# A change to a kernel

A Trainium2 kernel in raw Bass. Each change is traced through the code before it is run; then its result is given, and at the end why.

## The inputs

The reference program's inputs, by name, type and shape:

~~~text
x: float32 [2, 2048, 512]
ctx_1024: float32 [2, 77, 512]
L0_attn_W_in: float32 [1552, 512]
L0_attn_conv_w: float32 [1536, 4]
L0_attn_conv_b: float32 [1536]
L0_attn_A_param: float32 [16]
L0_attn_dt_bias: float32 [16]
L0_attn_W_out: float32 [512, 512]
L0_xattn_q_w: float32 [512, 512]
L0_xattn_q_b: float32 [512]
L0_xattn_k_w: float32 [512, 512]
L0_xattn_k_b: float32 [512]
L0_xattn_v_w: float32 [512, 512]
L0_xattn_v_b: float32 [512]
L0_xattn_o_w: float32 [512, 512]
L0_xattn_o_b: float32 [512]
L0_ffn_slot_query: float32 [1, 16, 512]
L0_ffn_d_Wq: float32 [512, 512]
L0_ffn_d_Wk: float32 [512, 512]
L0_ffn_d_Wv: float32 [512, 512]
L0_ffn_d_Wo: float32 [512, 512]
L0_ffn_d_bq: float32 [512]
L0_ffn_d_bk: float32 [512]
L0_ffn_d_bv: float32 [512]
L0_ffn_d_bo: float32 [512]
L0_ffn_c_Wq: float32 [512, 512]
L0_ffn_c_Wk: float32 [512, 512]
L0_ffn_c_Wv: float32 [512, 512]
L0_ffn_c_Wo: float32 [512, 512]
L0_ffn_c_bq: float32 [512]
L0_ffn_c_bk: float32 [512]
L0_ffn_c_bv: float32 [512]
L0_ffn_c_bo: float32 [512]
L0_ffn_e_ln_g: float32 [16, 512]
L0_ffn_e_ln_b: float32 [16, 512]
L0_ffn_e_W1: float32 [16, 512, 2048]
L0_ffn_e_b1: float32 [16, 2048]
L0_ffn_e_Wg: float32 [16, 512, 2048]
L0_ffn_e_bg: float32 [16, 2048]
L0_ffn_e_W2: float32 [16, 2048, 512]
L0_ffn_e_b2: float32 [16, 512]
~~~

## The kernel

This version passes the check below. Parts that the changes do not touch are left out, as marked.

~~~python
from contextlib import ExitStack
import concourse.bass as bass
import concourse.mybir as mybir
F32 = mybir.dt.float32
ALU = mybir.AluOpType
ACT = mybir.ActivationFunctionType
AX = mybir.AxisListType
P = 128
BATCH, SEQ, D = 2, 2048, 512
TOKENS = BATCH * SEQ
TILES = TOKENS // P
CHUNKS = SEQ // P
KC = D // P
HEADS = 16
HD = D // HEADS
HG = P // HD
GROUPS = HEADS // HG
TAPS = 4
HALO = TAPS - 1
CONV = 3 * D
CT = CONV // P
CTX = 77
SLOTS = 16
# ... lines 24 to 30 left out
UNIT = 4096
UNITS = 6
FQ = F // 4
def broadcast(ap, shape):
    return ap.broadcast_to(shape)
BT = 2 * P
BLOCKS = SEQ // BT
PAIRS = ((8, 9), (10, 11), (0, 1), (2, 3), (4, 5), (6, 7))
NP = len(PAIRS)
NX = 2
# ... lines 41 to 48 left out
class Stage:
# ... lines 50 to 58 left out
    def sb(self, name, shape):
        size = 1
        for n in shape[1:]:
            size *= n
        if self.arena is not None and self.used + size <= self.room:
            flat = self.arena[0:shape[0], self.used:self.used + size]
            self.used += size
            return shaped(flat, shape)
        return self.stack.enter_context(self.nc.sbuf_tensor(f"{self.tag}_{name}", shape, F32))
    def banks(self, n=8):
        return [self.stack.enter_context(self.nc.psum_tensor(f"{self.tag}_bank{i}", [P, 512], F32)) for i in range(n)]
    def sem(self, name):
        self.taken.append(self.nc.alloc_semaphore(f"{self.tag}_{name}"))
        return self.taken[-1]
    def sems(self, *names):
        return {n: self.sem(n) for n in names}
# ... lines 75 to 78 left out
    dims = dict(zip(names, shape[1:]))
    return flat.rearrange(f"p ({' '.join(names)}) -> p {' '.join(names)}", **dims)
# ... lines 81 to 91 stand in the diff
def cb_pairs(q):
    return NCB * (q // NP) + max(0, q % NP - NX + 1)
def x_pairs(q):
    return NX * (q // NP) + min(q % NP + 1, NX)
def project_pair(nc, pe, hold, q, bank):
    s, b = hold["mix"], q // NP
    if q % NP == 0:
        pe.wait_ge(hold["xT_in"][b % 2], 16 * (b // 2 + 1))
# ... lines 100 to 102 left out
            last = nc.tensor.matmul(bank[:, i * BT:(i + 1) * BT], hold["win"][:, k, m * P:(m + 1) * P],
                                    hold["xT"][b % 2][:, k, :], start=(k == 0), stop=(k == KC - 1))
    last.then_inc(s["proj_done"], 1)
def take_pair(nc, act, hold, q, bank):
    s, b, taps, convb = hold["mix"], q // NP, hold["taps"], hold["convb"]
    m0 = PAIRS[q % NP][0]
    proj, conv = hold["proj"][b % 2], hold["conv"][b % 2]
    act.wait_ge(s["proj_done"], q + 1)
    if q >= 2 * NP:
        act.wait_ge(s["convCB"], cb_pairs(q - 2 * NP))
        act.wait_ge(s["y_done"], 2 * (b - 2) + 2)
    if b:
        act.wait_ge(s["proj_out"], q - NP + 1)
        nc.scalar.activation(proj[:, m0:m0 + 2, 0:HALO], hold["proj"][(b - 1) % 2][:, m0:m0 + 2, BT:BT + HALO], ACT.Copy).then_inc(s["halo_done"], 1)
    nc.scalar.activation(proj[:, m0:m0 + 2, HALO:], bank[:].rearrange("p (m t) -> p m t", m=2), ACT.Copy).then_inc(s["halo_done"], 1)
    for i in range(2):
        last = nc.scalar.activation(conv[:, m0 + i, :], bank[:, i * BT:(i + 1) * BT], ACT.Identity, bias=convb[:, m0 + i:m0 + i + 1], scale=taps[:, m0 + i, HALO:TAPS])
    last.then_inc(s["proj_out"], 1)
def halo_steps(q):
    return q + 1 + max(0, q + 1 - NP)
def weigh_taps(nc, act, hold, q):
    s, b, taps = hold["mix"], q // NP, hold["taps"]
    m0, n = PAIRS[q % NP][0], x_pairs(q)
    proj, product = hold["proj"][b % 2], hold["product"][(n - 1) % 2]
    act.wait_ge(s["halo_done"], halo_steps(q))
    wait_later(act, s["convX"], n - 2)
    if b == 0:
        act.wait_ge(s["halo_zeros"], 1)
    for k in range(HALO):
        for i in range(2):
            last = nc.scalar.activation(product[:, k, i, :], proj[:, m0 + i, k:k + BT], ACT.Copy, scale=taps[:, m0 + i, k:k + 1])
    last.then_inc(s["prod_done"], 1)
# ... lines 135 to 143 left out
        last = nc.gpsimd.tensor_tensor(conv, conv, product[:, k, :, :], ALU.add)
        last.then_inc(s["convX_step"] if k < HALO - 1 else s["convX"], 1)
def convolve(nc, dve, hold, q):
    s, b, taps = hold["mix"], q // NP, hold["taps"]
# ... lines 148 to 153 left out
    for k in range(HALO):
        if k:
            dve.wait_ge(s["conv_step"], 2 * (n - 1) + k)
        for i in range(2):
            last = nc.vector.scalar_tensor_tensor(conv[:, m0 + i, :], proj[:, m0 + i, k:k + BT], taps[:, m0 + i, k:k + 1],
                                                  conv[:, m0 + i, :], ALU.mult, ALU.add)
        last.then_inc(s["conv_step"] if k < HALO - 1 else s["convCB"], 1)
# ... lines 161 to 167 stand in the diff
        zrelu = st.sb("zrelu", [P, BATCH, 512])
        zexp = zln = zabs
        arow = zrelu
        atok = st.sb("atok", [P, BATCH, CHUNKS, HEADS])
        carry = st.sb("carry", [P, BATCH, CHUNKS, HEADS])
        carry2 = st.sb("carry2", [P, BATCH, CHUNKS, HEADS])
        cum = st.sb("cum", [P, BATCH, CHUNKS, HEADS])
# ... lines 175 to 182 stand in the diff
        rate = st.sb("rate", [P, BATCH, CHUNKS, HEADS])
        rateT = st.sb("rateT", [P, 2 * BATCH, P])
        wv = st.sb("wv", [P, KC, D])
        wq, wkT = hold["q_w"], hold["o_w"]
        ctxT = st.sb("ctxT", [P, KC, BATCH * CTX])
        kb = st.sb("kb", [P, GROUPS])
        qb = st.sb("qb", [P, GROUPS])
        bk = st.sb("bk", [P, GROUPS])
        vb = st.sb("vb", [CTX, D])
        vtok = hold["v"]
        slotT = st.sb("slotT", [P, KC, SLOTS])
        sqbd = st.sb("sqbd", [P, GROUPS, HG, SLOTS])
# ... lines 195 to 205 stand in the diff
            for q in range(QB):
                act.dma_start(bias[HD * q:HD * q + HEADS, :], io["dt_bias"].rearrange("(h o) -> h o", o=1)).then_inc(s["small"], 16)
                act.dma_start(apar[HD * q:HD * q + HEADS, :], io["A_param"].rearrange("(h o) -> h o", o=1)).then_inc(s["small"], 16)
        SMALL_AP = 2 * QB * 16
# ... lines 210 to 244 stand in the diff
                nc.gpsimd.memset(bias[:], 0.0).then_inc(s["zeros"], 1)
                nc.gpsimd.memset(apar[:], 0.0).then_inc(s["zeros"], 1)
                nc.gpsimd.memset(hold["ident"][:], 0.0).then_inc(s["zeros"], 1)
                nc.gpsimd.memset(tri[:], 1.0).then_inc(s["zeros"], 1)
                nc.gpsimd.memset(ones[:], 1.0).then_inc(s["zeros"], 1)
                nc.gpsimd.memset(hold["mask"][:], 0.0).then_inc(s["zeros"], 1)
                pool.wait_ge(s["zeros"], 7)
                nc.gpsimd.affine_select(out=hold["ident"][:], in_=hold["ident"][:], compare_op=ALU.not_equal, fill=1.0, base=0,
                                        pattern=[[-1, P]], channel_multiplier=1).then_inc(s["consts"], 1)
                nc.gpsimd.affine_select(out=tri[:], in_=tri[:], compare_op=ALU.is_ge, fill=0.0, base=0,
                                        pattern=[[1, P]], channel_multiplier=-1).then_inc(s["consts"], 1)
                nc.gpsimd.affine_select(out=hold["mask"][:], in_=hold["mask"][:], compare_op=ALU.is_ge, fill=NEG, base=0,
                                        pattern=[[-1, CTX]], channel_multiplier=1).then_inc(s["consts"], 1)
                nc.gpsimd.memset(sqbd[:], 0.0).then_inc(s["zeros"], 1)
                nc.gpsimd.memset(hold["proj"][0][:, :, 0:HALO], 0.0).then_inc(hold["mix"]["halo_zeros"], 1)
                pool.wait_ge(s["consts"], 2)
                nc.gpsimd.tensor_copy(hold["tri"][:], tri[:]).then_inc(s["consts"], 1)
                for q in range(NX):
# ... lines 263 to 323 stand in the diff
                    for i in range(2):
                        last = nc.tensor.transpose(RATES[:, (2 * b + i) * P:(2 * b + i + 1) * P], rate[:, b, i * 8:(i + 1) * 8, :], hold["ident"][:])
                last.then_inc(s["rates_turned"], 1)
                pe.wait_ge(s["kT_in"], 16)
                pe.wait_ge(s["sq_ready"], 1)
                pe.wait_ge(s["norm_steps"], 1)
# ... lines 330 to 335 left out
                for g in range(GROUPS):
                    half = (g % 2) * HG * SLOTS
                    last = nc.tensor.matmul(KBIAS[half:half + HG * SLOTS, g // 2:g // 2 + 1], sqbd[:, g, :, :], bk[:, g:g + 1],
                                            start=True, stop=True)
                last.then_inc(s["kbias_ready"], 1)
            @block.scalar
# ... lines 342 to 365 stand in the diff
                    act.wait_ge(s["m1_ready"], k + 1)
                    nc.scalar.activation(hold["m1"][:, k, :], M1[k][:, 0:SROWS], ACT.Copy).then_inc(s["m1_done"], 1)
            def running_sums(dve, sums, carry, out, first, before):
                step = first
                for c in range(1, CHUNKS):
                    dve.wait_ge(s["carry_steps"], step)
                    nc.vector.tensor_tensor(carry[:, :, c, :], carry[:, :, c - 1, :],
                                            before.rearrange("p (b c h) -> p b c h", b=BATCH, c=CHUNKS)[:, :, c - 1, :],
                                            ALU.add).then_inc(s["carry_steps"], 1)
                    step += 1
                dve.wait_ge(s["carry_steps"], step)
                return nc.vector.tensor_tensor(out[:], sums.rearrange("p (b c h) -> p b c h", b=BATCH, c=CHUNKS), carry[:], ALU.add)
            @block.vector
            def _(dve):
# ... lines 380 to 385 stand in the diff
                    dve.wait_ge(s["dt_steps"], b + 1)
                    nc.vector.tensor_scalar(arow[:, b, :], arow[:, b, :], apar[:], None, ALU.mult).then_inc(s["a_ready"], 1)
# ... lines 388 to 425 stand in the diff
LN_STEPS = 14
MAGIC = 0x5F3759DF
def norm_factors(nc, dve, sem, first, x, stats):
# ... lines 429 to 432 left out
        last = nc.vector.bn_stats(stats[:, i, 0:6], x[i])
# ... lines 434 to 437 left out
        last = nc.vector.bn_aggr(stats[:, i, 6:8], stats[:, i, 0:6])
    last.then_inc(sem, 1)
    dve.wait_ge(sem, first + 2)
    nc.vector.tensor_tensor(var, var, stats[:, 0:n, 7:8], ALU.add).then_inc(sem, 1)
# ... lines 442 to 444 left out
    nc.vector.tensor_scalar(y.bitcast(INT), y.bitcast(INT), -1.0, float(MAGIC), ALU.mult, ALU.add).then_inc(sem, 1)
# ... lines 446 to 451 left out
        last = nc.vector.scalar_tensor_tensor(y, t, 1.5, y, ALU.add, ALU.mult)
# ... lines 453 to 456 left out
    var, y, t, half = stats[:, 0, 8:9], stats[:, 0, 9:10], stats[:, 0, 10:11], stats[:, 0, 12:13]
# ... lines 458 to 479 left out
        last = nc.vector.tensor_scalar(out[i], x[i], stats[:, i, 6:7], stats[:, i, 9:10], ALU.subtract, ALU.mult)
    return last
def mixer_parts(nc, io, hold, st):
    wout = hold["wout"]
# ... lines 484 to 493 left out
    bank, SC = hold["banks"], hold["score_banks"]
    PROJ, BTURN, XTURN, SCORE = bank[0:2], bank[2], bank[3], [SC[:, i, :] for i in range(4)]
    STATE, Y, OUT, LAST_OUT = BTURN, XTURN, SCORE[0:2], (bank[0][:], bank[3][:])
    s = hold["mix"]
    x_arrived, x1_stored, rate_in, xT_in = st.pair("x_arrived"), st.pair("x1_stored"), st.pair("rate_in"), hold["xT_in"]
# ... lines 499 to 513 left out
    def store(sp, c):
# ... lines 515 to 518 left out
    def project(pe, q):
        if q <= LAST_PAIR:
            project_pair(nc, pe, hold, q, PROJ[q % 2])
# ... lines 522 to 528 left out
                last = nc.tensor.transpose(BTURN[:, g * P:(g + 1) * P], conv[:, 4 + g, at:at + P], hold["ident"][:])
# ... lines 530 to 533 left out
            last = nc.tensor.transpose(XTURN[:, g * P:(g + 1) * P], conv[:, 8 + g, at:at + P], hold["ident"][:])
# ... lines 535 to 572 left out
    def take(act, q):
        if q <= LAST_PAIR:
            take_pair(nc, act, hold, q, PROJ[q % 2])
            if q % NP < NX:
                weigh_taps(nc, act, hold, q)
    def normalise(act, c):
# ... lines 579 to 607 left out
    def residual(dve, c):
# ... lines 609 to 611 left out
        for b in range(BATCH):
            dve.wait_ge(s["out_done"], 2 * c + b + 1)
            nc.vector.tensor_tensor(xr[u][:, b, :], outputs(c)[b], x_in[u][:, b, :], ALU.add).then_inc(s["res_done"], 1)
    def norm(dve, c):
# ... lines 616 to 619 left out
        nc.vector.scalar_tensor_tensor(stats[u][:, :, 11:12], stats[u][:, :, 6:7], -1.0, stats[u][:, :, 9:10], ALU.mult, ALU.mult).then_inc(s["stats_done"], 1)
# ... lines 621 to 626 left out
def fetch_unit(sp, io, dst, arrived, e, unit):
    kind, half = unit // 2, unit % 2
    if kind < 2:
        src = (io["e_W1"], io["e_Wg"])[kind].rearrange("e (p k) f -> e p (k f)", p=P)[bass.ds(e, 1), :, half * UNIT:(half + 1) * UNIT]
        sp.dma_start(dst, src.rearrange("o p f -> (o p) f")).then_inc(arrived, 16)
# ... lines 632 to 638 stand in the diff
        hold["score_banks"] = mt.stack.enter_context(nc.psum_tensor("mix_scores", [P, HG, 512], F32))
        first = mixer_parts(nc, io, hold, mt)
        with Stage(nc, "crs", hold["win"][:].rearrange("p k n -> p (k n)"), KC * CONV) as st:
            cross_rows(nc, io, hold, ring, ring_in, st, first)
def cross_rows(nc, io, hold, ring, ring_in, st, first):
# ... lines 644 to 694 left out
            last = nc.tensor.transpose(TOK[:, k * P:(k + 1) * P], x1[u][:, k * P:(k + 1) * P], hold["ident"][:])
# ... lines 696 to 719 left out
                last = nc.tensor.transpose(SC[0:CTX, g, h * P:(h + 1) * P], pr[:, h * GROUPS + g, :], hold["ident"][:])
# ... lines 721 to 738 left out
    def turn_x2(pe, t, u):
        pe.wait_ge(s["x2_done"], t + 1)
        wait_later(pe, s["z_added"], 2 * t)
        for k in range(KC):
            last = nc.tensor.transpose(TO[:, k * P:(k + 1) * P], x2[u][:, k * P:(k + 1) * P], hold["ident"][:])
        last.then_inc(s["x2_turned"], 1)
    def slot_scores(pe, t, u):
        pe.wait_ge(s["x2T_done"], t + 1)
        wait_later(pe, s["slot_exp"], t)
        for m in range(SM):
            for k in range(KC):
                last = nc.tensor.matmul(SLOT[:, m * P:(m + 1) * P], hold["m1"][:, k, m * P:(m + 1) * P], x2T[u][:, k, :],
                                        start=(k == 0), stop=(k == KC - 1))
        last.then_inc(s["slot_sc"], 1)
# ... lines 753 to 756 left out
            last = nc.tensor.transpose(SLOT[:, SROWS + m * P:SROWS + (m + 1) * P], sp_pr[:, m, :], hold["ident"][:])
# ... lines 758 to 773 left out
    def take_x2T(act, t, u, half):
        act.wait_ge(s["x2_turned"], t + 1)
        wait_later(act, s["slot_sc"], t - 1)
        wait_later(act, x2T_stored[u], 16 * half)
        nc.scalar.activation(x2T[u][:].rearrange("p k t -> p (k t)"), TO[:], ACT.Copy).then_inc(s["x2T_done"], 1)
    def slot_exponents(act, t):
        act.wait_ge(s["slot_shift"], t + 1)
        wait_later(act, s["z_added"], 2 * t)
        wait_later(act, s["slot_sum"], 2 * t)
        nc.scalar.activation(alpha[:], drop[:], ACT.Exp).then_inc(s["slot_alpha"], 1)
        wait_later(act, s["slot_turned"], t)
        for m in range(SM):
            last = nc.scalar.activation(sp_pr[:, m, :], SLOT[:, m * P:(m + 1) * P], ACT.Exp, bias=shift[:, m:m + 1], scale=SCALE,
                                        accum_out=tile_sum[:, m:m + 1])
        last.then_inc(s["slot_exp"], 1)
# ... lines 789 to 806 left out
    def take_scores(dve, t, causal):
        src = scores
        dve.wait_ge(s["sc_done"], t + 1)
        wait_later(dve, s["pr_turned"], HG * t)
        if causal:
            nc.vector.tensor_tensor(probs, src, broadcast(hold["mask"][:].unsqueeze(1).unsqueeze(2), [P, HG, GROUPS, CTX]), ALU.add).then_inc(s["masked"], 1)
            src = probs
            dve.wait_ge(s["masked"], 1 if t == 0 else 2)
        nc.vector.tensor_reduce(top[:].rearrange("p (i h) -> p i h", i=HG), src, AX.X, ALU.max).then_inc(s["top_done"], 1)
        dve.wait_ge(s["top_done"], t + 1)
        nc.vector.tensor_tensor(probs, src, broadcast(top[:].rearrange("p (i h) -> p i h", i=HG).unsqueeze(3), [P, HG, GROUPS, CTX]),
                                ALU.subtract).then_inc(s["shifted"], 1)
# ... lines 819 to 827 left out
        first = 3 * t
# ... lines 829 to 838 left out
    def denominators(dve, t):
        dve.wait_ge(s["exp_done"], t + 1)
        nc.vector.tensor_reduce(den[:], pr[:], AX.X, ALU.add).then_inc(s["den_done"], 1)
        dve.wait_ge(s["den_done"], t + 1)
        wait_later(dve, s["normed"], t)
        nc.vector.reciprocal(rden[:], den[:]).then_inc(s["rden_done"], 1)
# ... lines 845 to 850 left out
    def add_tokens(dve, t, b):
        if isinstance(t, int) and t == 0:
            dve.wait_ge(s["zeros"], 1)
        for m, of in enumerate((TOK, TO)):
            z = hold["z"][:, b, m, :]
            dve.wait_ge(s["z_done"], 2 * t + m + 1)
            nc.vector.scalar_tensor_tensor(z, z, alpha[:, m:m + 1], of[:], ALU.mult, ALU.add).then_inc(s["z_added"], 1)
    def residual(dve, t, u):
# ... lines 859 to 861 left out
        nc.vector.tensor_tensor(xr[:], TO[:], x1b[u][:], ALU.add).then_inc(s["res_done"], 1)
    def norm(dve, t):
        dve.wait_ge(s["res_done"], t + 1)
        norm_column(nc, dve, s["ln_step"], COLUMN_STEPS * t, xr[:], stats).then_inc(s["stats_done"], 1)
    def add_bias(pool, t, u, half):
        pool.wait_ge(x1_in[u], 16 * (half + 1))
        wait_later(pool, s["res_done"], t - 1)
        nc.gpsimd.tensor_tensor(x1b[u][:], x1[u][:], ob[:], ALU.add).then_inc(s["x1b_done"], 1)
    def normalise(pool, t):
        pool.wait_ge(s["rden_done"], t + 1)
        nc.gpsimd.tensor_tensor(pr[:], pr[:], broadcast(rden[:].unsqueeze(2), [P, HEADS, CTX]), ALU.mult).then_inc(s["normed"], 1)
    def tiles(eng, body):
        def alone(*ts):
            for t in ts:
                body(t, t % 2, t // 2, lambda d, t=t: (t + d) // CHUNKS)
        def loop(first, end, b):
# ... lines 878 to 885 stand in the diff
    def before(t, tiles):
        return not isinstance(t, int) or t >= tiles
    def ahead(t, tiles):
        return not isinstance(t, int) or t + tiles <= LAST
    END = CHUNKS - 1
    MAIN = first["last_pair"]
    with nc.Block() as block:
        @block.sync
        def _(sp):
# ... lines 895 to 897 left out
            for c in range(CHUNKS):
# ... lines 899 to 906 left out
                if c == 1:
                    for dst, src in ((hold["q_w"], io["q_w"]), (hold["o_w"], io["o_w"])):
                        sp.dma_start(dst[:], src.rearrange("(k p) n -> p k n", p=P)).then_inc(hold["cross_in"], 16)
                    sp.dma_start(hold["qbias"][:], io["q_b"]).then_inc(hold["cross_in"], 16)
                if c == END - 1:
# ... lines 912 to 916 left out
                    sp.dma_start(ob[:], broadcast(io["o_b"].rearrange("(o n) -> o n", o=1), [P, D])).then_inc(s["ob_in"], 16)
            def step(t, u, half, seq):
                if ahead(t, 2):
                    load(sp, t + 2, u)
# ... lines 921 to 929 stand in the diff
                        sp.dma_start(dst[:], src.rearrange("(k p) n -> p k n", p=P)).then_inc(hold["slot_w_in"], 16)
                if isinstance(t, int) and t in FIRST_UNITS:
                    for unit in FIRST_UNITS[t]:
# ... lines 933 to 940 left out
        def _(pe):
            pe.wait_ge(mix["zeros"], 1)
# ... lines 943 to 959 left out
            first["weigh_steps"](pe, END)
            score(pe, 0, 0)
            queries(pe, 1)
# ... lines 963 to 977 stand in the diff
                if ahead(t, 2):
                    queries(pe, t + 2)
                if before(t, 1):
# ... lines 981 to 987 left out
        def _(act):
            first["take"](act, NP)
            for c in range(END):
                q = 3 * c + NP + 1
                first["take_b"](act, c)
                first["take"](act, q)
                if c:
                    first["normalise"](act, c - 1)
                first["take"](act, q + 1)
                first["take"](act, q + 2)
            take_x1T(act, 0)
            take_x1T(act, 1)
# ... lines 1000 to 1019 stand in the diff
            take_slotsT(act, LAST)
        @block.vector
        def _(dve):
            nc.vector.memset(hold["top"][:], NEG)
            nc.vector.memset(hold["sum"][:], 0.0)
            dve.wait_ge(mix["zeros"], 1)
            def taps(q):
                if q <= MAIN and q % NP >= NX:
                    convolve(nc, dve, hold, q)
            for c in range(END):
                q = 3 * c + NP + 1
                first["weigh_x"](dve, c)
                first["mask_scores"](dve, c)
# ... lines 1033 to 1041 stand in the diff
            first["mask_scores"](dve, END)
            dve.wait_ge(hold["cross_in"], 3 * 16)
            take_queries(dve, 0)
            first["rate_outputs"](dve, END)
            take_scores(dve, 0, True)
# ... lines 1047 to 1069 stand in the diff
            slot_sums(dve, LAST, 1)
            add_tokens(dve, LAST, 1)
        @block.gpsimd
        def _(pool):
            nc.gpsimd.memset(first["state"][:], 0.0).then_inc(mix["zeros"], 1)
# ... lines 1075 to 1080 left out
            def step(t, u, half, seq):
# ... lines 1082 to 1084 left out
                if isinstance(t, int) and t == 0:
                    pool.wait_ge(mix["res_done"], BATCH * CHUNKS)
                    nc.gpsimd.memset(hold["z"][:], 0.0).then_inc(s["zeros"], 1)
# ... lines 1088 to 1090 left out
def experts_stage(nc, io, hold, ring, ring_in):
    with Stage(nc, "exp") as st:
# ... lines 1093 to 1127 left out
        bank = st.banks()
# ... lines 1129 to 1175 left out
                last = nc.tensor.transpose(bank[2][:, i * P:(i + 1) * P], gu[:].rearrange("r (p i) -> r i p", i=4)[:, i, :], hold["ident"][:])
# ... lines 1177 to 1213 left out
        with nc.Block() as block:
# ... lines 1215 to 1312 left out
                    nc.tensor.matmul(out, o[:, k * P:(k + 1) * P], hold["ident"][0:ROWS, 0:ROWS], start=True, stop=False)
# ... lines 1314 to 1364 left out
            def _(dve):
# ... lines 1366 to 1374 left out
                for hh in range(HG):
                    r = slice(hh * HD, (hh + 1) * HD)
                    src = bank[4][r, :].rearrange("p (gb h q) -> p gb h q", h=HG, q=SLOTS)[:, :, hh, :].rearrange("p (g b) q -> p g b q", g=GROUPS)
# ... lines 1378 to 1426 left out
def combine_stage(nc, io, hold):
    with Stage(nc, "cmb") as st:
# ... lines 1429 to 1440 left out
        bank = st.banks()
# ... lines 1442 to 1452 left out
        def store(sp, i, u):
# ... lines 1454 to 1469 left out
                    last = nc.tensor.transpose(bank[2 + u][:, at:at + P], pr[u][:, j, m * P:(m + 1) * P], hold["ident"][:])
# ... lines 1471 to 1478 left out
        def take_scores(dve, i, u, b):
            dve.wait_ge(s["sc_done"], i + 1)
            wait_later(dve, s["shifted"], i - 1)
            nc.vector.scalar_tensor_tensor(sc[u][:], bank[u][:].rearrange("p (t r) -> p t r", t=T2), SCALE,
                                           broadcast(hold["kb2"][:, b, :, :].rearrange("p g r -> p (g r)").unsqueeze(1), [P, T2, SROWS]),
                                           ALU.mult, ALU.add).then_inc(s["sc_out"], 1)
            dve.wait_ge(s["sc_out"], i + 1)
            nc.vector.tensor_reduce(top[u][:], sc[u][:].rearrange("p t (h q) -> p (t h) q", q=SLOTS), AX.X, ALU.max).then_inc(s["top_done"], 1)
        def denominators(dve, i, u):
            dve.wait_ge(s["exp_done"], i + 1)
            nc.vector.tensor_reduce(den[:], pr[u][:].rearrange("p t (h q) -> p (t h) q", q=SLOTS), AX.X, ALU.add).then_inc(s["den_done"], 1)
            dve.wait_ge(s["den_done"], i + 1)
            wait_later(dve, s["normed"], i - 1)
            nc.vector.reciprocal(rden[u][:], den[:]).then_inc(s["rden_done"], 1)
# ... lines 1493 to 1509 left out
        def normalise(act, i, u, half):
# ... lines 1511 to 1524 left out
        def steps(eng, body):
            def alone(*ts):
                for i in ts:
                    body(i, i % 2, i // 2, lambda d, i=i: (i + d) // PER_SEQ)
            def loop(first, end, b):
                with eng.Fori(first // 2, end // 2) as p:
                    for u in (0, 1):
                        body(2 * p + u, u, p, lambda d: b)
# ... lines 1533 to 1537 left out
        def before(i, n):
            return not isinstance(i, int) or i >= n
        def ahead(i, n):
            return not isinstance(i, int) or i + n <= LAST
# ... lines 1542 to 1602 left out
def decoder_layer(nc, io):
    with Stage(nc, "all") as keep:
        ring = keep.sb("ring", [P, UNITS, UNIT])
        ring_in = [nc.alloc_semaphore(f"ring_in{i}") for i in range(UNITS)]
        hold = dict(
            arena=ring[:].rearrange("p u n -> p (u n)"),
            ident=keep.sb("ident", [P, P]),
# ... lines 1610 to 1628 left out
                hold["win"] = mxw.sb("win", [P, KC, CONV])
                hold["wout"] = mxw.sb("wout", [P, KC, D])
                hold["taps"] = mxw.sb("taps", [P, CT, TAPS])
                hold["convb"] = mxw.sb("convb", [P, CT])
# ... lines 1633 to 1638 left out
                hold["mixer_in"] = mxw.sem("mixer_in")
# ... lines 1640 to 1682 left out
    io = {name: nc.dram_tensor(f"in_{name}", a.shape, F32, kind="ExternalInput").ap() for name, a in arrays.items()}
# ... lines 1684 to 1691 left out
~~~

## The check

Each version is built for the chip and then run in the instruction-level simulator with its race detector on. The run must end, and the outputs must be finite and agree with the reference within bounds. A version can fail by a data race, a semaphore race, a deadlock, NaN or inf, wrong values, a read of memory that it has not written, or a refusal by the build. The simulator fills memory that was never written with NaN and refuses most reads of bytes that still belong to an earlier tile. The race detector takes semaphore waits and drains, with what follows from them, as order. Queue order serves between TensorE's matmuls and transposes, except in the row-tile case below; on another engine it does not order a compute instruction's write after an earlier compute instruction's read, whatever the distance. It also counts as data races, when nothing orders them, two engines on one PSUM bank and 32-partition quadrant, reads included; two matmuls from different row tiles of one tiling mode into one bank and quadrant; and two Pool instructions in which different Q7 cores both read or both write the same 16 partitions, the cores being counted from each operand's start partition. A wait on an engine's compute instruction covers its earlier compute instructions. Most reads of SBUF or PSUM bytes last written under another tensor's name are refused, padding included.

## Change 1, to the kernel above

~~~diff
--- before.py
+++ after.py
@@ -81,11 +81,6 @@
 def wait_later(eng, sem, value):
     if not isinstance(value, int) or value > 0:
         eng.wait_ge(sem, value)
-def mixer_weights(sp, io, hold, sem):
-    for dst, src in ((hold["win"], io["WinT"][:, 0:CONV].rearrange("(k p) n -> p k n", p=P)), (hold["taps"], io["conv_w"]),
-                     (hold["convb"], io["conv_b"]), (hold["wout"], io["WoutT"].rearrange("(k p) n -> p k n", p=P))):
-        sp.dma_start(dst[:], src).then_inc(sem, 16)
-MIXER_WEIGHTS = 4 * 16
 MIXER_SEMS = ("zeros", "halo_zeros", "proj_done", "proj_out", "halo_done", "tap_done", "conv_step", "convCB", "prod_done", "convX_step", "convX",
               "b_turned", "btok_done", "x_turned", "xs_done", "scores_done", "scores_masked", "state_done",
               "state_added", "y_done", "yT_done", "out_done", "res_done", "ln_step", "stats_done", "x1_done")
@@ -161,7 +156,7 @@
 def tables_stage(nc, io, hold):
     with Stage(nc, "tab", hold["arena"], PROJ0_AT) as st:
         wdt = st.sb("wdt", [P, KC, HD])
-        xblk = [st.sb(f"xblk{i}", [P, KC, 512]) for i in range(3)]
+        xblk = [st.sb(f"xblk{i}", [P, SEQ]) for i in range(3)]
         bias = st.sb("bias", [P, 1])
         apar = st.sb("apar", [P, 1])
         zabs = st.sb("zabs", [P, BATCH, 512])
@@ -175,8 +170,8 @@
         neg = st.sb("neg", [P, BATCH, CHUNKS, HEADS])
         pos = st.sb("pos", [P, BATCH, CHUNKS, HEADS])
         cume = st.sb("cume", [P, BATCH, CHUNKS, HEADS])
-        norm = st.sb("norm", [P, BATCH, CHUNKS, HEADS])
-        rnorm = st.sb("rnorm", [P, BATCH, CHUNKS, HEADS])
+        norm = st.sb("norm", [P, CHUNKS, HEADS])
+        rnorm = st.sb("rnorm", [P, CHUNKS, HEADS])
         tri = st.sb("tri", [P, P])
         ones = st.sb("ones", [P, P])
         wk = shaped(hold["z"][:].rearrange("p b m d -> p (b m d)"), [P, KC, D])
@@ -195,11 +190,12 @@
         bank = st.banks()
         PROJ, RATES = bank[6:8], bank[5]
         M1, KBIAS = (bank[0], bank[1], bank[3], bank[4]), bank[5]
-        s = st.sems("consts", "zeros", "small", "wdt_in", "ctx_in", "kw_in", "vw_in", "qw_in", "kT_in", "blk_used",
+        s = st.sems("consts", "zeros", "small", "wdt_in", "ctx_in", "kw_in", "vw_in", "qw_in", "kT_in", "vb_in", "slot_in", "taps_in", "blk_used",
                     "dt_ready", "softplus", "dt_steps", "a_ready", "a_turned", "atok_ready", "cum_ready", "exp_ready",
                     "sums1", "sums2", "carry_steps", "norm_steps", "tables_ready", "tables_done", "rates_turned", "rates_out", "rates_stored", "k_ready", "v_ready", "vtok_ready",
                     "q_ready", "sq_ready", "m1_ready", "kbias_ready", "kbd_done", "m1_done")
         blk_in = [st.sem(f"blk_in{i}") for i in range(3)]
+        win_in = [st.sem(f"win_in{i}") for i in range(3)]
         QB = SEQ // 512
         def small_loads(act):
             act.wait_ge(s["zeros"], 3)
@@ -210,35 +206,49 @@
         with nc.Block() as block:
             @block.sync
             def _(sp):
-                def block_in(i):
-                    sp.dma_start(xblk[i % 3][:], io["xT"][:, i * 512:(i + 1) * 512].rearrange("(k p) n -> p k n", p=P)).then_inc(blk_in[i % 3], 16)
-                block_in(0)
+                def token_rows(i):
+                    b, k = i // KC, i % KC
+                    if i >= 3:
+                        sp.wait_ge(s["blk_used"], i - 2)
+                    sp.dma_start(xblk[i % 3][:], io["xT"][k * P:(k + 1) * P, b * SEQ:(b + 1) * SEQ]).then_inc(blk_in[i % 3], 16)
+                def weights_in(dst, src, sem):
+                    sp.dma_start(dst[:], src.rearrange("(k p) n -> p k n", p=P)).then_inc(sem, 16)
+                def projection_weights(i):
+                    n = (2, 0, 1)[i] * D
+                    sp.dma_start(hold["win"][:, :, n:n + D], io["WinT"][:, n:n + D].rearrange("(k p) n -> p k n", p=P)).then_inc(win_in[i], 16)
+                def mixer_tokens(b):
+                    sp.dma_start(hold["xT"][b][:], io["xT"][:, b * BT:(b + 1) * BT].rearrange("(k p) n -> p k n", p=P)).then_inc(hold["xT_in"][b], 16)
+                weights_in(wk, io["k_w"], s["kw_in"])
+                sp.dma_start(ctxT[:], io["ctxT"].rearrange("(k p) n -> p k n", p=P)).then_inc(s["ctx_in"], 16)
+                sp.dma_start(kb[:], io["k_b"]).then_inc(s["ctx_in"], 16)
+                projection_weights(0)
+                mixer_tokens(0)
                 sp.wait_ge(s["zeros"], 1)
                 sp.dma_start(wdt[:, :, 0:HEADS], io["WinT"][:, CONV:].rearrange("(k p) n -> p k n", p=P)).then_inc(s["wdt_in"], 16)
-                def weights_in(dst, src, sem):
-                    sp.dma_start(dst[:], src.rearrange("(k p) n -> p k n", p=P)).then_inc(sem, 16)
-                for i in range(1, BATCH * QB):
-                    if i >= 3:
-                        sp.wait_ge(s["blk_used"], i - 2)
-                    block_in(i)
-                    if i == QB + 1:
-                        weights_in(wk, io["k_w"], s["kw_in"])
-                        sp.dma_start(ctxT[:], io["ctxT"].rearrange("(k p) n -> p k n", p=P)).then_inc(s["ctx_in"], 16)
-                        sp.dma_start(slotT[:], io["slotT"].rearrange("(k p) n -> p k n", p=P)).then_inc(s["ctx_in"], 16)
-                        sp.dma_start(vb[:], broadcast(io["v_b"].rearrange("(o n) -> o n", o=1), [CTX, D])).then_inc(s["ctx_in"], 16)
-                        for dst, src in ((kb, io["k_b"]), (qb, io["d_bq"]), (bk, io["d_bk"])):
-                            sp.dma_start(dst[:], src).then_inc(s["ctx_in"], 16)
-                        weights_in(wv, io["v_w"], s["vw_in"])
-                for b in range(2):
-                    sp.dma_start(hold["xT"][b][:], io["xT"][:, b * BT:(b + 1) * BT].rearrange("(k p) n -> p k n", p=P)).then_inc(hold["xT_in"][b], 16)
-                mixer_weights(sp, io, hold, hold["mixer_in"])
+                token_rows(0)
+                token_rows(1)
+                sp.dma_start(hold["taps"][:], io["conv_w"]).then_inc(s["taps_in"], 16)
+                sp.dma_start(hold["convb"][:], io["conv_b"]).then_inc(s["taps_in"], 16)
+                weights_in(wv, io["v_w"], s["vw_in"])
+                token_rows(2)
+                sp.dma_start(vb[:], broadcast(io["v_b"].rearrange("(o n) -> o n", o=1), [CTX, D])).then_inc(s["vb_in"], 16)
+                for i in range(3, 2 * KC):
+                    token_rows(i)
+                projection_weights(1)
+                projection_weights(2)
+                sp.dma_start(slotT[:], io["slotT"].rearrange("(k p) n -> p k n", p=P)).then_inc(s["slot_in"], 16)
+                for dst, src in ((qb, io["d_bq"]), (bk, io["d_bk"])):
+                    sp.dma_start(dst[:], src).then_inc(s["slot_in"], 16)
                 weights_in(wq, io["d_Wq"], s["qw_in"])
                 weights_in(wkT, io["d_WkT"], s["kT_in"])
+                mixer_tokens(1)
+                weights_in(hold["wout"], io["WoutT"], hold["mixer_in"])
                 sp.wait_ge(s["rates_out"], 1)
                 for b in range(BATCH):
                     for i in range(2):
                         sp.dma_start(io["rates"].rearrange("(i c b g) t -> i b c g t", i=2, b=BATCH, g=GROUPS)[i, b], rateT[:, 2 * b + i, :]).then_inc(s["rates_stored"], 16)
                 sp.wait_ge(s["rates_stored"], 16 * 2 * BATCH)
+                sp.wait_ge(hold["mixer_in"], 16)
             @block.gpsimd
             def _(pool):
                 nc.gpsimd.memset(wdt[:], 0.0).then_inc(s["zeros"], 1)
@@ -263,61 +273,69 @@
                     add_taps(nc, pool, hold, q)
             @block.tensor
             def _(pe):
-                pe.wait_ge(s["wdt_in"], 16)
-                def step_sizes(b, qs):
-                    for q in qs:
-                        i = b * QB + q
-                        pe.wait_ge(blk_in[i % 3], 16 * (i // 3 + 1))
+                def step_sizes(i):
+                    b, k = i // KC, i % KC
+                    pe.wait_ge(blk_in[i % 3], 16 * (i // 3 + 1))
+                    for q in range(QB):
+                        last = nc.tensor.matmul(bank[b][HD * q:HD * (q + 1), :], wdt[:, k, :], xblk[i % 3][:, q * 512:(q + 1) * 512],
+                                                start=(k == 0), stop=(k == KC - 1))
+                    last.then_inc(s["blk_used"], 1)
+                def keys():
+                    pe.wait_ge(s["ctx_in"], 2 * 16)
+                    pe.wait_ge(s["kw_in"], 16)
+                    for g in range(GROUPS):
                         for k in range(KC):
-                            last = nc.tensor.matmul(bank[b][HD * q:HD * (q + 1), :], wdt[:, k, :], xblk[i % 3][:, k, :],
-                                                    start=(k == 0), stop=(k == KC - 1))
-                        last.then_inc(s["blk_used"], 1)
-                step_sizes(0, range(QB))
-                step_sizes(1, range(2))
-                pe.wait_ge(s["ctx_in"], 6 * 16)
-                pe.wait_ge(s["kw_in"], 16)
-                for g in range(GROUPS):
-                    for k in range(KC):
-                        last = nc.tensor.matmul(bank[2 + g // 2][:, (g % 2) * 256:(g % 2) * 256 + BATCH * CTX], wk[:, k, g * P:(g + 1) * P],
-                                                ctxT[:, k, :], start=(k == 0), stop=(k == KC - 1))
-                last.then_inc(s["k_ready"], 1)
-                step_sizes(1, range(2, QB))
-                pe.wait_ge(s["vw_in"], 16)
-                for b in range(BATCH):
+                            last = nc.tensor.matmul(bank[2 + g // 2][:, (g % 2) * 256:(g % 2) * 256 + BATCH * CTX], wk[:, k, g * P:(g + 1) * P],
+                                                    ctxT[:, k, :], start=(k == 0), stop=(k == KC - 1))
+                    last.then_inc(s["k_ready"], 1)
+                def values(b):
+                    pe.wait_ge(s["vw_in"], 16)
                     for k in range(KC):
                         last = nc.tensor.matmul(bank[4 + b][0:CTX, :], ctxT[:, k, b * CTX:(b + 1) * CTX], wv[:, k, :],
                                                 start=(k == 0), stop=(k == KC - 1))
                     last.then_inc(s["v_ready"], 1)
                 def turn_steps(b):
+                    pe.wait_ge(s["kbd_done"], 1)
+                    pe.wait_ge(s["consts"], 2)
                     pe.wait_ge(s["a_ready"], b + 1)
                     for sub in range(4):
-                        last = nc.tensor.transpose(bank[6 + b][:, sub * P:(sub + 1) * P], arow[:, b, sub * P:(sub + 1) * P], hold["ident"][:])
+                        last = nc.tensor.transpose(bank[2 + b][:, sub * P:(sub + 1) * P], arow[:, b, sub * P:(sub + 1) * P], hold["ident"][:])
                     last.then_inc(s["a_turned"], 1)
                 def project(q):
+                    pe.wait_ge(win_in[q // 2], 16)
                     project_pair(nc, pe, hold, q, PROJ[q % 2])
-                pe.wait_ge(s["consts"], 2)
+                keys()
+                project(0)
+                pe.wait_ge(s["wdt_in"], 16)
+                step_sizes(0)
+                step_sizes(1)
+                values(0)
+                step_sizes(2)
+                step_sizes(3)
+                values(1)
+                for i in range(KC, 2 * KC):
+                    step_sizes(i)
                 turn_steps(0)
+                project(1)
+                project(2)
                 turn_steps(1)
                 pe.wait_ge(s["atok_ready"], BATCH)
                 nc.tensor.matmul(bank[0][:], tri[:], atok[:], start=True, stop=True)
                 nc.tensor.matmul(bank[1][:], ones[:], atok[:], start=True, stop=True).then_inc(s["sums1"], 1)
-                pe.wait_ge(hold["mixer_in"], MIXER_WEIGHTS)
-                project(0)
+                project(3)
                 pe.wait_ge(s["exp_ready"], 1)
                 pe.wait_ge(s["cum_ready"], 1)
                 nc.tensor.matmul(bank[0][:], tri[:], neg[:], start=True, stop=True)
                 nc.tensor.matmul(bank[1][:], ones[:], neg[:], start=True, stop=True).then_inc(s["sums2"], 1)
-                project(1)
-                project(2)
+                project(4)
+                project(5)
                 pe.wait_ge(s["qw_in"], 16)
-                pe.wait_ge(s["kbd_done"], 1)
+                pe.wait_ge(s["slot_in"], 3 * 16)
                 for g in range(GROUPS):
                     for k in range(KC):
                         last = nc.tensor.matmul(bank[2][:, g * SLOTS:(g + 1) * SLOTS], wq[:, k, g * P:(g + 1) * P], slotT[:, k, :],
                                                 start=(k == 0), stop=(k == KC - 1))
                 last.then_inc(s["q_ready"], 1)
-                for q in range(3, NP):
-                    project(q)
                 pe.wait_ge(s["tables_done"], BATCH)
                 pe.wait_ge(s["vtok_ready"], BATCH)
                 for b in range(BATCH):
@@ -342,24 +360,29 @@
             def _(act):
                 small_loads(act)
                 act.wait_ge(s["small"], SMALL_AP)
+                def take(q):
+                    take_pair(nc, act, hold, q, PROJ[q % 2])
+                    if q < NX:
+                        weigh_taps(nc, act, hold, q)
+                act.wait_ge(s["taps_in"], 2 * 16)
+                take(0)
                 for b in range(BATCH):
-                    act.wait_ge(s["blk_used"], QB * (b + 1))
+                    act.wait_ge(s["blk_used"], KC * (b + 1))
                     nc.scalar.activation(zabs[:, b, :], bank[b][:], ACT.Abs, bias=bias[:]).then_inc(s["softplus"], 1)
                     nc.scalar.activation(zrelu[:, b, :], bank[b][:], ACT.Relu, bias=bias[:]).then_inc(s["softplus"], 1)
                     act.wait_ge(s["softplus"], 4 * b + 2)
                     nc.scalar.activation(zexp[:, b, :], zabs[:, b, :], ACT.Exp, scale=-1.0).then_inc(s["softplus"], 1)
                     act.wait_ge(s["softplus"], 4 * b + 3)
                     nc.scalar.activation(zln[:, b, :], zexp[:, b, :], ACT.Ln, bias=1.0).then_inc(s["softplus"], 1)
+                take(1)
+                take(2)
                 act.wait_ge(s["cum_ready"], 1)
                 nc.scalar.activation(neg[:], cum[:], ACT.Exp, scale=-1.0).then_inc(s["exp_ready"], 1)
                 nc.scalar.activation(pos[:], cum[:], ACT.Exp).then_inc(s["exp_ready"], 1)
                 act.wait_ge(s["exp_ready"], 1)
                 nc.scalar.activation(hold["decay"][:], neg[:, 0, :, :], ACT.Copy).then_inc(s["tables_ready"], 1)
-                act.wait_ge(hold["mixer_in"], MIXER_WEIGHTS)
-                for q in range(NP):
-                    take_pair(nc, act, hold, q, PROJ[q % 2])
-                    if q < NX:
-                        weigh_taps(nc, act, hold, q)
+                for q in range(3, NP):
+                    take(q)
                 act.wait_ge(s["rates_turned"], 1)
                 nc.scalar.activation(rateT[:].rearrange("p i t -> p (i t)"), RATES[:], ACT.Copy).then_inc(s["rates_out"], 1)
                 for k in range(KC):
@@ -380,6 +403,17 @@
                 nc.vector.memset(carry[:, :, 0, :], 0.0)
                 nc.vector.memset(carry2[:, :, 0, :], 0.0).then_inc(s["carry_steps"], 1)
                 dve.wait_ge(s["small"], SMALL_AP)
+                dve.wait_ge(s["k_ready"], 1)
+                for i in range(GROUPS // 2):
+                    gs = slice(2 * i, 2 * i + 2)
+                    last = nc.vector.tensor_tensor(hold["k"][:, :, gs, :].rearrange("p b g s -> p g b s"),
+                                                   bank[2 + i][:].rearrange("p (g r) -> p g r", g=2)[:, :, 0:BATCH * CTX].rearrange("p g (b s) -> p g b s", b=BATCH),
+                                                   broadcast(kb[:, gs].unsqueeze(2).unsqueeze(3), [P, 2, BATCH, CTX]), ALU.add)
+                last.then_inc(s["kbd_done"], 1)
+                dve.wait_ge(s["vb_in"], 16)
+                for b in range(BATCH):
+                    dve.wait_ge(s["v_ready"], b + 1)
+                    nc.vector.tensor_tensor(vtok[:, b, :], bank[4 + b][0:CTX, :], vb[:], ALU.add).then_inc(s["vtok_ready"], 1)
                 for b in range(BATCH):
                     dve.wait_ge(s["softplus"], 4 * (b + 1))
                     nc.vector.tensor_tensor(arow[:, b, :], zrelu[:, b, :], zln[:, b, :], ALU.add).then_inc(s["dt_steps"], 1)
@@ -388,38 +422,30 @@
                 for b in range(BATCH):
                     dve.wait_ge(s["a_turned"], b + 1)
                     nc.vector.tensor_copy(atok[:, b, :, :].rearrange("p (q i) h -> p i q h", q=QB),
-                                          bank[6 + b][:].rearrange("p (i q h) -> p i q h", i=4, q=QB)[:, :, :, 0:HEADS]).then_inc(s["atok_ready"], 1)
+                                          bank[2 + b][:].rearrange("p (i q h) -> p i q h", i=4, q=QB)[:, :, :, 0:HEADS]).then_inc(s["atok_ready"], 1)
                 dve.wait_ge(s["sums1"], 1)
                 running_sums(dve, bank[0][:], carry, cum, 1, bank[1][:]).then_inc(s["cum_ready"], 1)
-                dve.wait_ge(s["k_ready"], 1)
-                dve.wait_ge(s["zeros"], 8)
-                for i in range(GROUPS // 2):
-                    gs = slice(2 * i, 2 * i + 2)
-                    last = nc.vector.tensor_tensor(hold["k"][:, :, gs, :].rearrange("p b g s -> p g b s"),
-                                                   bank[2 + i][:].rearrange("p (g r) -> p g r", g=2)[:, :, 0:BATCH * CTX].rearrange("p g (b s) -> p g b s", b=BATCH),
-                                                   broadcast(kb[:, gs].unsqueeze(2).unsqueeze(3), [P, 2, BATCH, CTX]), ALU.add)
-                last.then_inc(s["kbd_done"], 1)
-                for b in range(BATCH):
-                    dve.wait_ge(s["v_ready"], b + 1)
-                    nc.vector.tensor_tensor(vtok[:, b, :], bank[4 + b][0:CTX, :], vb[:], ALU.add).then_inc(s["vtok_ready"], 1)
+                convolve(nc, dve, hold, NX)
                 dve.wait_ge(s["sums2"], 1)
                 running_sums(dve, bank[0][:], carry2, cume, CHUNKS, bank[1][:]).then_inc(s["norm_steps"], 1)
+                def by_head(x):
+                    return x.rearrange("p c (g h) -> p c g h", g=GROUPS)
                 dve.wait_ge(s["exp_ready"], 2)
                 dve.wait_ge(s["norm_steps"], 1)
-                nc.vector.tensor_tensor(norm[:], pos[:], cume[:], ALU.mult).then_inc(s["norm_steps"], 1)
+                nc.vector.tensor_tensor(norm[:], pos[:, 1, :, :], cume[:, 1, :, :], ALU.mult).then_inc(s["norm_steps"], 1)
+                nc.vector.reciprocal(rate[:, 0, :, :].rearrange("p c (h g) -> p c g h", g=GROUPS), by_head(cume[:, 0, :, :])).then_inc(s["tables_done"], 1)
                 dve.wait_ge(s["norm_steps"], 2)
                 nc.vector.reciprocal(rnorm[:], norm[:]).then_inc(s["norm_steps"], 1)
                 dve.wait_ge(s["norm_steps"], 3)
-                for b in range(BATCH):
-                    nc.vector.tensor_tensor(rate[:, b, :, :].rearrange("p c (h g) -> p c g h", g=GROUPS), pos[:, 0, :, :].rearrange("p c (g h) -> p c g h", g=GROUPS),
-                                            rnorm[:, b, :, :].rearrange("p c (g h) -> p c g h", g=GROUPS), ALU.mult).then_inc(s["tables_done"], 1)
+                nc.vector.tensor_tensor(rate[:, 1, :, :].rearrange("p c (h g) -> p c g h", g=GROUPS), by_head(pos[:, 0, :, :]),
+                                        by_head(rnorm[:]), ALU.mult).then_inc(s["tables_done"], 1)
                 dve.wait_ge(s["q_ready"], 1)
                 for h in range(HG):
                     r = slice(h * HD, (h + 1) * HD)
                     last = nc.vector.tensor_tensor(sqbd[r, :, h, :], bank[2][r, 0:GROUPS * SLOTS].rearrange("p (g q) -> p g q", g=GROUPS),
                                                    broadcast(qb[r, :].unsqueeze(2), [HD, GROUPS, SLOTS]), ALU.add)
                 last.then_inc(s["sq_ready"], 1)
-                for q in range(NX, NP):
+                for q in range(NX + 1, NP):
                     convolve(nc, dve, hold, q)
                 dve.wait_ge(s["kbias_ready"], 1)
                 nc.vector.tensor_scalar(hold["kbias"][:], KBIAS[:, 0:SM], SCALE, None, ALU.mult).then_inc(s["tables_done"], 1)
@@ -632,7 +658,10 @@
     else:
         src = io["e_W2"].rearrange("e (q p s) n -> e p q (s n)", q=4, p=P)[bass.ds(e, 1), :, 2 * half:2 * half + 2, :]
         sp.dma_start(dst.rearrange("p (q n) -> p q n", q=2), src.rearrange("o p q n -> (o p) q n")).then_inc(arrived, 16)
-FIRST_UNITS = {2: (0, 1), CHUNKS - 2: (2, 3), CHUNKS: (4, 5)}
+MIXER_OVER = 5
+LATE_ROWS = {0: CHUNKS - 2, 2: CHUNKS - 1}
+LATE_STORES = {1: CHUNKS - 2, 3: CHUNKS - 1}
+FIRST_UNITS = {MIXER_OVER: (0, 1), CHUNKS - 2: (2, 3), CHUNKS: (4, 5)}
 def mixer_cross_stage(nc, io, hold, ring, ring_in):
     with Stage(nc, "mix", hold["arena"], PROJ1_AT) as mt:
         hold["banks"] = mt.banks(4)
@@ -878,8 +907,8 @@
             with eng.Fori(first // 2, end // 2) as i:
                 for u in (0, 1):
                     body(2 * i + u, u, i, lambda d: b)
-        alone(0, 1, 2, 3)
-        loop(4, CHUNKS - 2, 0)
+        alone(*range(MIXER_OVER + 1))
+        loop(MIXER_OVER + 1, CHUNKS - 2, 0)
         alone(CHUNKS - 2, CHUNKS - 1, CHUNKS, CHUNKS + 1)
         loop(CHUNKS + 2, TILES - 2, 1)
         alone(TILES - 2, TILES - 1)
@@ -921,9 +950,9 @@
                 if before(t, 1):
                     store_x2(sp, t - 1, 1 - u)
                     store_x2T(sp, t - 1, 1 - u)
-                if isinstance(t, int) and t < 2:
-                    first["store"](sp, END - 1 + t)
-                if isinstance(t, int) and t == 2:
+                if isinstance(t, int) and t in LATE_STORES:
+                    first["store"](sp, LATE_STORES[t])
+                if isinstance(t, int) and t == MIXER_OVER:
                     for w in range(2):
                         sp.wait_ge(first["x1_stored"][w], 16 * CHUNKS // 2)
                     for dst, src in ((hold["dwv"], io["d_Wv"]), (hold["dwo"], io["d_Wo"])):
@@ -963,15 +992,15 @@
             first["project_out"](pe, END)
             def step(t, u, half, seq):
                 turn_probs(pe, t)
-                if before(t, 1):
-                    turn_x2(pe, t - 1, 1 - u)
                 if ahead(t, 2):
                     turn_x1(pe, t + 2, u, half + 1)
                 weigh_values(pe, t, seq(0))
                 if before(t, 1):
-                    slot_scores(pe, t - 1, 1 - u)
+                    turn_x2(pe, t - 1, 1 - u)
                 if ahead(t, 1):
                     score(pe, t + 1, seq(1))
+                if before(t, 1):
+                    slot_scores(pe, t - 1, 1 - u)
                 project_out(pe, t)
                 if before(t, 1):
                     turn_slots(pe, t - 1)
@@ -1000,20 +1029,19 @@
             exponents(act, 0)
             def step(t, u, half, seq):
                 take_probsT(act, t)
-                if before(t, 1):
-                    take_x2T(act, t - 1, 1 - u, half - 1 + u)
                 if ahead(t, 2):
                     take_x1T(act, t + 2)
                 take_yT(act, t)
                 if before(t, 1):
-                    slot_exponents(act, t - 1)
+                    take_x2T(act, t - 1, 1 - u, half - 1 + u)
                 if ahead(t, 1):
                     exponents(act, t + 1)
                 if before(t, 1):
+                    slot_exponents(act, t - 1)
                     take_slotsT(act, t - 1)
                 scale_rows(act, t, u, half)
-                if isinstance(t, int) and t < 2:
-                    first["normalise"](act, END - 1 + t)
+                if isinstance(t, int) and t in LATE_ROWS:
+                    first["normalise"](act, LATE_ROWS[t])
             tiles(act, step)
             take_x2T(act, LAST, 1, TILES // 2 - 1)
             slot_exponents(act, LAST)
@@ -1033,9 +1061,12 @@
                 taps(q)
                 first["rate_outputs"](dve, c)
                 first["advance_state"](dve, c)
+                if c == END - 2:
+                    taps(q + 1)
                 if c:
                     first["norm"](dve, c - 1)
-                taps(q + 1)
+                if c != END - 2:
+                    taps(q + 1)
                 first["residual"](dve, c)
                 taps(q + 2)
             first["weigh_x"](dve, END)
@@ -1047,23 +1078,24 @@
             denominators(dve, 0)
             take_queries(dve, 1)
             first["residual"](dve, END)
+            first["norm"](dve, END - 1)
             def step(t, u, half, seq):
                 if before(t, 2):
                     add_tokens(dve, t - 2, seq(-2))
                 if ahead(t, 1) and before(t, 1):
                     take_queries(dve, t + 1)
+                if ahead(t, 1):
+                    take_scores(dve, t + 1, isinstance(t, int) and (t + 1) % CHUNKS == 0)
                 if before(t, 1):
                     slot_maxima(dve, t - 1, seq(-1))
                 if ahead(t, 1):
-                    take_scores(dve, t + 1, isinstance(t, int) and (t + 1) % CHUNKS == 0)
+                    denominators(dve, t + 1)
                 if before(t, 1):
                     slot_sums(dve, t - 1, seq(-1))
                 residual(dve, t, u)
-                if ahead(t, 1):
-                    denominators(dve, t + 1)
                 norm(dve, t)
-                if isinstance(t, int) and t < 2:
-                    first["norm"](dve, END - 1 + t)
+                if isinstance(t, int) and t == 1:
+                    first["norm"](dve, END)
             tiles(dve, step)
             add_tokens(dve, LAST - 1, 1)
             slot_maxima(dve, LAST, 1)
~~~

### Trace

1. The hunks, in the diff's order.
- `mixer_weights` and `MIXER_WEIGHTS` go.
- `xblk` becomes `[P, SEQ]`; `norm` and `rnorm` lose the batch axis.
- New semaphores `vb_in`, `slot_in`, `taps_in`, `win_in[0..2]`.
- The SP loads are reordered; `step_sizes` now goes by contraction chunk.
- PE tables order changes; the turned `arow` moves from banks 6, 7 to banks 2, 3.
- ACT takes pair 0 first, then 1 and 2, then 3 to 5.
- DVE moves the key and value adds up, drops `wait_ge(s["zeros"], 8)`, runs `convolve(NX)` early, and splits the rates.
- `MIXER_OVER = 5`, `LATE_ROWS`, `LATE_STORES`, `FIRST_UNITS` and `tiles` bounds change.
- The cross steps on PE, ACT and DVE are reordered.
- The DVE mixer loop moves `taps(q + 1)` ahead of `norm` at `c == END - 2`; `norm(END - 1)` moves before the steps.

2. Spaces and shapes. `xblk` was 4*512 = 2048 elements per partition and is now SEQ = 2048. `norm` and `rnorm` shrink from 512 to 256 elements each. No space grows.

3. Do the weight thirds match the pairs? `project(q)` waits `win_in[q // 2]`. Pairs 0, 1 are blocks 8 to 11, columns 1024 to 1535, loaded by `projection_weights(0)` with n = 2*512. Pairs 2, 3 read columns 0 to 511, part 1. Pairs 4, 5 read 512 to 1023, part 2. All agree.

4. Do four open groups in one bank damage each other? `step_sizes` leaves `bank[b][HD*q:HD*(q+1), :]` open for q = 0..3 across four calls. Each is its own 32-partition quadrant. The Trainium skill's page "PSUM — Partial Sum Buffer" states that `first_mm` clears bits per bank and written quadrant, and that groups in different quadrants are independent. K is 128 throughout, so there is one row tile. The sums stand.

5. The loads behind the early adds. `keys()` waits `ctx_in` at 32, the total of exactly two DMAs (`ctxT`, `kb`), and DVE receives `kb` through `k_ready`. `vb` has `vb_in` at 16. `slotT`, `qb`, `bk` total 48, which PE awaits before `q_ready`. `taps` and `convb` total 32, awaited by ACT before `take(0)`.

6. Does the lost `zeros >= 8` expose `sqbd`? Pool clears `sqbd`, then clears the halo and raises `halo_zeros`. ACT's `weigh_taps` for q = 0 waits `halo_zeros` before any `softplus` increment, and DVE waits `softplus` at 4 long before it writes `sqbd`. A wait on the later Pool memset covers the earlier one. Ordered by another path.

7. Banks 2 and 3 are reused by `turn_steps`, which first waits `kbd_done`, after DVE has read the keys. The slot query writes bank 2 after PE has waited `atok_ready` at BATCH. Banks 0 and 1 are rewritten for `sums1` after the same wait, which follows ACT's reads through `softplus` and `a_ready`. No bank overlap is seen in these.

8. Does the tables stage stall? PE reaches `project(1)` after `turn_steps(0)`, which needs `a_ready` 1, which needs ACT's first softplus. ACT does both softplus rounds (blk_used 4 and 8) before `take(1)`, and PE issues all eight chunks before `turn_steps(0)`. DVE's `convolve(2)` needs `take(2)`, which ACT issues before it waits `cum_ready`. This order drains.

9. Rates: for batch 0 the former value pos/(pos*cume) equals 1/cume. `norm_steps` runs 1, 2, 3 against waits 1, 2, 3, and `tables_done` reaches 2 before kbias makes it 3. The arithmetic holds.

10. The mixer loop on DVE. With SEQ 2048, CHUNKS is 16 and END is 15, so `c == END - 2` means c = 13. There q = 3*13 + 6 + 1 = 46. BLOCKS = 2048/256 = 8 and NP = 6, giving 48 pairs, 0 to 47. The line defining `last_pair` is left out; eight blocks of six pairs require 47. `taps(47)` tests `47 <= MAIN` and 47 % 6 = 5 >= NX = 2, so `convolve(47)` really runs.

11. Who feeds `convolve(47)`? It reads `proj` and `conv` for the pair (6, 7) of block 7, both written by ACT in `take_pair(47)`. Its own waits are in left-out lines, but those bytes have no other writer. ACT's loop is printed and unchanged:
`first["take"](act, q)`; `if c: first["normalise"](act, c - 1)`; `first["take"](act, q + 1)`.
At c = 13 that is take(46), normalise(12), take(47).

12. What does `normalise(12)` need? It applies the statistics of chunk 12. DVE's `norm(dve, 12)` produces them and raises `stats_done`. The wait in `normalise` is among the left-out lines, yet the data can only come from that call.

13. Neighbouring trips. At c = 1, DVE runs taps(10), then norm(0), then taps(11); ACT runs take(10), normalise(0), take(11). These match. At c = 12, q = 43, and the order is still norm(11) before taps(44). At c = 13 the new order is taps(46), ..., `taps(q + 1)` = convolve(47), then norm(12). DVE stands before norm(12) until ACT takes pair 47, and ACT stands in normalise(12) until DVE has done norm(12). Could another call supply norm(12)? `first["norm"](dve, END - 1)` is chunk 14 and the step at t = 1 is chunk 15. No other call supplies it. At c = 14, q = 49 exceeds MAIN, so only c = 13 meets this.

14. Remaining places. Late rows: DVE does norm(14) before the steps and norm(15) at t = 1; ACT normalises them at t = 0 and 2; SP stores at t = 1 and 3, then waits both `x1_stored` at t = 5 before units 0 and 1 reach the arena. `loop(6, 14)` keeps whole pairs. In the cross step, PE scores t+1 before slot scores t-1. DVE takes scores, then maxima, and ACT takes exponents, then slot exponents. These orders agree. Which bank `weigh_values` writes is left out.

15. Weighing. The tables stage orders its accesses on the printed lines. The mixer loop holds a two-engine cycle at c = 13, present on every schedule, since both queues issue in program order. It rests on two unseen waits that the data flow forces. The forecast is a hang: ACT stuck in normalise(12), DVE in convolve(47), with PE, SP and Pool stalling behind them.

Verdict before the run: it deadlocks (chance of passing: 5 in 100).

### Result

The version deadlocked.

~~~text
DeadlockException: Deadlock detected!
simulate(): machine quiescent with 5 timeline(s) still parked — deadlock:
  Core 0: ACT waits for DVE, DVE waits for ACT.
  The program has branches, so an instruction said to be still to come may never run.
  Core 0: ACT is stuck at I-4830 (EventSemaphore, just before kernel.py:609): mxw_stats_done (Sem135) is 12 and must be >= 13. DVE I-6579 (TensorScalarPtr, kernel.py:646) would add 1, but comes 25 instructions after I-6537, where DVE is stuck; 3 more instructions would add to it.
  Core 0: DVE is stuck at I-6537 (EventSemaphore, just before kernel.py:153): mxw_proj_out (Sem114) is 47 and must be >= 48. ACT I-4840 (Activation, kernel.py:114) would add 1, but comes 8 instructions after I-4830, where ACT is stuck.
  Core 0: SP is stuck at I-731 (DMACopy, kernel.py:539): mxw_res_done (Sem133) is 26 and must be >= 28. DVE I-6583 (TensorTensor, kernel.py:640) would add 1, but comes 27 instructions after I-6537, where DVE is stuck; 5 more instructions would add to it.
  Core 0: PL is stuck at I-8049 (EventSemaphore, just before kernel.py:898): crs_ob_in (Sem143) is 0 and must be >= 16. SP I-744 (DMACopy, kernel.py:946) would add 16, but comes 9 instructions after I-731, where SP is stuck.
  Core 0: PE is stuck at I-2290 (EventSemaphore, just before kernel.py:555): mxw_convCB (Sem118) is 31 and must be >= 32. DVE I-6545 (TensorScalarPtr, kernel.py:153) would add 1, but comes 6 instructions after I-6537, where DVE is stuck.
~~~

## Trying a fix

Step 13 found it: `mxw_stats_done` at 12 of 13 holds ACT in `normalise(12)`, and `mxw_proj_out` at 47 of 48 holds DVE in `convolve(47)`. A repair needs orders that form no cycle; moving ACT's `take(47)` forward keeps the early tap work, which reverting DVE would lose.

~~~diff
--- before.py
+++ after.py
@@ -1021,7 +1021,10 @@
                 first["take_b"](act, c)
                 first["take"](act, q)
+                if c == END - 2:
+                    first["take"](act, q + 1)
                 if c:
                     first["normalise"](act, c - 1)
-                first["take"](act, q + 1)
+                if c != END - 2:
+                    first["take"](act, q + 1)
                 first["take"](act, q + 2)
             take_x1T(act, 0)
~~~

ACT now raises `proj_out` to 48 before it waits for chunk 12's statistics, so DVE passes `convolve(47)` and reaches `norm(12)`. PE likely issued pair 47's projection before its stop at `convCB` 32. Every count stays the same. The risk is a reuse of `xr` or `stats` that leaned on `normalise(12)` preceding pair 47; chunk 15 has no such pair, so explicit waits are likely. A fault hidden in the cross steps remains possible. Chance of passing: 85 in 100.

The patched version passed the check.

The run confirms that issuing `take(47)` before `normalise(12)` cures the cycle and keeps DVE's early `convolve(47)`; the patched version was not run on a chip. At that trip ACT gives up normalising ahead of pair 47. Putting DVE's `taps(q + 1)` back behind `norm` would also break the cycle. The forecast's words on PE's projection and on explicit waits guess at left-out lines. The pass bears out the first: `convCB` reaches 32 only through `convolve(47)`, so PE must issue pair 47's projection before that wait. On the reuse of `xr` and `stats` it shows only that the check found no fault.

## Why change 1 failed

Two in-order streams deadlock when each waits on an instruction that the other issues later; the rule follows from the code and the message. Before the change both loops dealt with the previous chunk's norm ahead of pair `q + 1` on every trip that had both, which kept them in step. A chip would hang too (not run): the Trainium skill's page "Debugging Trainium Hangs" names an unsatisfiable set of semaphore waits as a usual cause.

The trace in hindsight. Step 13 decided it, by setting DVE's new order beside ACT's unchanged one; steps 10 to 12 supplied the numbers. Steps 10, 12 and 13 hold, and so does what step 11 concludes, but its words that those bytes have no other writer are too wide. `convolve` itself also writes `conv`, and `hold["proj"][b % 2]` and `hold["conv"][b % 2]` serve every second block. What decides is that the values of pair 47 come into them through `take_pair(47)`.

Step 10 rested on the left-out definition of `last_pair`, and steps 11 and 12 on left-out waits inferred from data flow. The message settles all three. Step 15 went too far in saying that the printed lines order the accesses of the tables stage: that stage calls `convolve`, whose first waits are left out, as step 11 says. Step 14 left open which bank `weigh_values` writes. The failing run stopped before DVE and PE reached the cross steps, but the patched version keeps them as the change wrote them and passes.

To carry over. When a change moves a wait or a signal on one in-order engine, set its new order beside the orders of the engines that it exchanges signals with. Check that they do not form a cycle in which each waits for something that the next issues only after its own wait. A special case for one trip of a loop needs this check on that trip.
